# A change to a kernel

A Trainium2 kernel in raw Bass. Each change is traced through the code before it is run; then its result is given, and at the end why.

## The inputs

The reference program's inputs, by name, type and shape:

~~~text
x: float32 [16, 256, 256]
ctx_1024: float32 [16, 256, 256]
L0_attn_w_qkv: float32 [256, 768]
L0_attn_w_o: float32 [256, 256]
L0_xattn_Wq: float32 [256, 256]
L0_xattn_bq: float32 [256]
L0_xattn_Wk: float32 [256, 256]
L0_xattn_bk: float32 [256]
L0_xattn_Wv: float32 [256, 256]
L0_xattn_bv: float32 [256]
L0_xattn_Wo: float32 [256, 256]
L0_xattn_bo: float32 [256]
L0_ffn_w_gate: int32 [768, 256]
L0_ffn_w_up: int32 [768, 256]
L0_ffn_w_down: int32 [256, 768]
~~~

## The kernel

This version passes the check below. Parts that the changes do not touch are left out, as marked.

~~~python
from contextlib import ExitStack
import concourse.bass as bass
from concourse import mybir
P = 128
SEQS, SEQ, D = 16, 256, 256
HEADS, HD = 16, 16
HIDDEN = 768
TT = SEQ // P
DK = D // P
HK = HIDDEN // P
PAIRS = HEADS // 2
SLOT = P // 2
TERMS = 3 * HD
VW = 32
VSTEP = 20
VCOLS = HEADS * VSTEP + VW - VSTEP
EPS = 1e-5
MASKED = -1e30
# ... lines 19 to 21 left out
WEIGHTS = ["sq", "sk", "sv", "so", "cq", "ck", "cv", "co"]
BUFFERS = ("s0", "s1", "c0", "c1")
BLOCKS = {"q": ("hi", "hi", "lo"), "k": ("lo", "hi", "hi")}
BANKS = 3
# ... lines 26 to 31 stand in the diff
WEIGH_AT = {"s": (3, 4, 7, 9), "c": (3, 4, 7, 8)}
PLACES = {
    ("split", "x"): ("s", -12.55), ("project", "sq"): ("s", -10.2), ("project", "sk"): ("s", -5.1), ("value", "sv"): ("s", -2.3),
    ("maxima", "s"): ("s", 7.8), ("normalise", "s", 0): ("s", 20.5), ("normalise", "s", 1): ("s", 20.51), ("turn", "s"): ("s", 21.5),
# ... lines 36 to 42 left out
ELSEWHERE = {
    ("split", "x"): {0: -4.6, 1: -7.55, 2: -8.5, 12: -13.6, 15: -6.6}, ("project", "sq"): {0: -2.3, 1: -5.3, 2: -6.3, 15: -4.5},
    ("project", "sk"): {0: -1.3, 1: -3.3, 2: -4.3, 15: -3.3}, ("value", "sv"): {0: -0.3, 1: -3.3, 15: -2.2},
    ("transpose", "x1"): {0: 24.65, 1: 24.65, 15: 24.65}, ("project", "cq"): {0: 25.7, 1: 25.7, 14: 28.9, 15: 25.7},
    ("transpose", "x2"): {13: 26.65, 14: 26.65, 15: 24.65}, ("gate", "", 0): {13: 28.7, 14: 27.7, 15: 24.7},
    ("up", "", 0): {12: 30.8, 13: 28.75, 14: 27.75, 15: 24.72}, ("gate", "", 1): {12: 30.85, 13: 29.7, 14: 28.7, 15: 24.75},
    ("up", "", 1): {0: 31.55, 13: 29.75, 14: 28.75, 15: 25.75}, ("gate", "", 2): {12: 32.6, 13: 30.7, 14: 29.7, 15: 25.8},
# ... lines 50 to 55 stand in the diff
        at.append((t, len(at), step))
# ... lines 57 to 62 stand in the diff
                put(t0 + pair + 0.1, "scores", kind, n, pair)
                put(t0 + LAG + pair + 0.2, "exps", kind, n, pair)
                if kind == "s":
                    put(t0 + pair + 0.3, "mask", kind, n, pair)
            for w in range(4):
                put(t0 + LAG + WEIGH_AT[kind][w], "weigh", kind, n, w)
    for place, (kind, offset) in PLACES.items():
# ... lines 70 to 80 stand in the diff
STAGE = {(kind, n): stage_of(kind, n) for kind in "sc" for n in range(SEQS)}
BUFFER = {(kind, n): kind + str(n % 2) for kind, n in STAGE}
BUFFER["s", 2], BUFFER["c", SEQS - 2], BUFFER["c", SEQS - 1] = "c1", "s0", "s1"
IN_ORDER = sorted(STAGE, key=STAGE.get)
USED_BEFORE = {}
for at, stage in enumerate(IN_ORDER):
    USED_BEFORE[stage] = next((other for other in reversed(IN_ORDER[:at]) if BUFFER[other] == BUFFER[stage]), None)
def signals(step):
    kind, what, n, i = step
    out = {}
    if kind in BANKED:
        out["made"] = 1
        out[drained_by(step)] = 1
    if kind in ("transpose", "project", "turn", "gate"):
# ... lines 95 to 110 stand in the diff
            out["masked"] = 1
    if kind == "weigh":
        out["summed"] = out["unweighed"] = 1
    if kind == "split":
        out["split"] = 1
        out["loaded_" + what] = 16
    if kind == "norm":
        out["stats"] = out["normed"] = 1
        if what == "y":
            out[f"stored{n % ROWS}"] = 16
        if what == "s":
            out[f"loaded_rows{n % ROWS}"] = 16
    if (kind, what) == ("transpose", "x1"):
        out["residual"] = 1
# ... lines 125 to 153 stand in the diff
    stack = ExitStack()
    with stack:
        def sb(name, shape, dt=f32):
            return stack.enter_context(nc.sbuf_tensor(name, shape, dt))
# ... lines 158 to 161 left out
        ident = sb("ident", [P, P])
# ... lines 163 to 165 left out
        b_vo = sb("b_vo", [P, 2, D])
        half = sb("half", [P, 2])
        stacks = {w + b: sb(f"stack_{w}{b}", [P, PAIRS, SEQ], f32r) for b in BUFFERS for w in "qk"}
        values = {b: sb("values_" + b, [P, TT, VCOLS]) for b in BUFFERS}
        landed = {w: sb("landed_" + w, [P, DK, SEQ]) for w in ("x", "ctx")}
        t_hi = {w: sb("t_hi_" + w, [P, DK, SEQ], f32r) for w in ("x", "ctx", "x1", "x2")}
        t_lo = {w: sb("t_lo_" + w, [P, DK, SEQ], f32r) for w in ("x", "ctx", "x1", "x2")}
        rows = [sb(f"rows{b}", [P, TT, D]) for b in range(ROWS)]
        p_hi = [sb(f"p_hi{b}", [P, 2, SEQ], f32r) for b in range(2)]
        p_lo = [sb(f"p_lo{b}", [P, 2, SEQ], f32r) for b in range(2)]
        probs = sb("probs", [P, PROBS, 2, 2 * SEQ])
        o_un = sb("o_un", [P, 4, SEQ])
        o_tok = sb("o_tok", [P, TT, D])
# ... lines 179 to 185 stand in the diff
        h_lo = sb("h_lo", [P, HK, SEQ], f32r)
        tanh = sb("tanh", [P, 2, SEQ])
        hidden = [sb(f"hidden{b}", [P, 2, SEQ]) for b in range(2)]
        bn = sb("bn", [P, 2, 6])
# ... lines 190 to 205 stand in the diff
        def flat(t):
            return t[:].rearrange("p a b c -> p (a b c)") if len(t.shape) == 4 else t[:].rearrange("p a b -> p (a b)")
        w_hi2, w_lo2 = flat(w_hi), flat(w_lo)
        WCOLS = DK * D
        flat_probs = flat(probs)
# ... lines 211 to 223 stand in the diff
        def token_rows(dram, n):
            return dram.rearrange("(n t p) d -> n p t d", t=TT, p=P)[n]
        def bank_of(step):
# ... lines 227 to 270 stand in the diff
                        row = s * SLOT + TERMS
                        sp.dma_start(stacks["q" + BUFFER[what, n]][row:row + 1, :, :].bitcast(f32),
                                     max_t[s * PAIRS:(s + 1) * PAIRS, :].bitcast(f32)).then_inc(sem[f"max_sent{STAGE[what, n] % 2}"], 16)
                if (kind, what) == ("weigh", "s") and i == 0:
# ... lines 275 to 281 stand in the diff
                    sp.dma_start(token_rows(out, n), rows[n % ROWS][:]).then_inc(sem[f"stored{n % ROWS}"], 16)
            for b in range(ROWS):
                sp.wait_ge(sem[f"stored{b}"], TOTAL[f"stored{b}"])
        @block.tensor
        def _(pe):
            def split_matmuls(dst, lhs, rhs):
                terms = [(l, r, k) for k in range(DK) for l, r in ((lhs[0], rhs[0]), (lhs[1], rhs[0]), (lhs[0], rhs[1]))]
# ... lines 289 to 296 stand in the diff
                    if held:
                        pe.wait_ge(sem[drained_by(held)], AFTER[held, drained_by(held)])
                if kind == "transpose":
                    pe.wait_ge(sem["normed"], AFTER[("norm", {"x1": "s", "x2": "c"}[what], n, 0), "normed"])
                    for k in range(DK):
                        for tt in range(TT):
                            last = nc.tensor.transpose(two(bank)[:, k, tt * P:(tt + 1) * P],
                                                       rows[n % ROWS][:, tt, k * P:(k + 1) * P], ident[:])
                    last.then_inc(sem["made"], 1)
                if kind in ("project", "value"):
                    src = {"s": "x", "c": "ctx"}[what[0]] if what != "cq" else "x1"
                    if src == "x1":
                        pe.wait_ge(sem["drained"], AFTER[("transpose", "x1", n, 0), "drained"])
# ... lines 310 to 316 stand in the diff
                        if kind == "project":
                            last = split_matmuls(two(bank)[:, m, :],
                                                 [lambda k, w_=w_: w_[:, w, k, cols] for w_ in (w_hi, w_lo)],
                                                 [lambda k, t_=t_: t_[src][:, k, :] for t_ in (t_hi, t_lo)])
                        else:
                            last = split_matmuls(two(bank)[:, m, :],
                                                 [lambda k, t_=t_: t_[src][:, k, cols] for t_ in (t_hi, t_lo)],
                                                 [lambda k, w_=w_: w_[:, w, k, :] for w_ in (w_hi, w_lo)])
                    last.then_inc(sem["made"], 1)
                if kind in ("scores", "exps"):
                    q, k = (stacks[w + BUFFER[what, n]] for w in "qk")
                if kind == "scores":
                    if i == 0:
# ... lines 330 to 354 stand in the diff
                if kind == "exps":
# ... lines 356 to 368 stand in the diff
                    v = values[BUFFER[what, n]]
                    if i == 0:
                        made = ("value", what + "v", n, 0)
                        pe.wait_ge(sem[drained_by(made)], AFTER[made, drained_by(made)])
                    ready = "masked" if what == "s" else "exps"
                    pe.wait_ge(sem[ready], AFTER[("exps", what, n, 2 * i + 1), ready])
                    if AHEAD[step, "unweighed"]:
                        pe.wait_ge(sem["unweighed"], AHEAD[step, "unweighed"])
                    for kt in range(TT):
                        first = P if (kt == 1 and what == "s") else 0
                        for c in range(4):
                            head = 4 * i + c
                            weighed = probs[:, PAIR_AT["exps", what, n, 2 * i + c // 2], c % 2, kt * SEQ:(kt + 1) * SEQ - first]
                            last = nc.tensor.matmul(summed[c * VW:(c + 1) * VW, i % 2, first:SEQ],
                                                    v[:, kt, head * VSTEP:head * VSTEP + VW], weighed,
# ... lines 384 to 397 stand in the diff
                    for g in range(4):
                        last = nc.tensor.transpose(bank[:, g * P:(g + 1) * P], o_un[:, g, i * P:(i + 1) * P], ident[:])
                    last.then_inc(sem["made"], 1)
                if kind == "turn":
                    pe.wait_ge(sem["drained"], AFTER[("normalise", what, n, 1), "drained"])
                    for k in range(DK):
                        for tt in range(TT):
                            last = nc.tensor.transpose(two(bank)[:, k, tt * P:(tt + 1) * P], o_tok[:, tt, k * P:(k + 1) * P], ident[:])
                    last.then_inc(sem["made"], 1)
# ... lines 407 to 413 stand in the diff
                        last = split_matmuls(two(bank)[:, m, :],
                                             [lambda k, t_=t_: t_[:, k, tok] for t_ in (o_hi, o_lo)],
                                             [lambda k, w_=w_: w_[:, w, k, :] for w_ in (w_hi, w_lo)])
                    last.then_inc(sem["made"], 1)
# ... lines 418 to 424 stand in the diff
                            for part in (t_hi["x2"], t_lo["x2"]):
                                last = nc.tensor.matmul(two(bank)[:, c, :], gate_up[:, int(kind == "up"), k, h * P:(h + 1) * P], part[:, k, :],
                                                        start=(k == 0 and part is t_hi["x2"]), stop=(k == DK - 1 and part is t_lo["x2"]))
                    last.then_inc(sem["made"], 1)
                if kind == "down":
                    pe.wait_ge(sem["hidden"], AFTER[("up", "", n, KK - 1), "hidden"])
                    for m in range(TT):
                        tok = slice(m * P, (m + 1) * P)
                        for k in range(HK):
                            for part in (h_hi, h_lo):
                                last = nc.tensor.matmul(two(bank)[:, m, :], part[:, k, tok], down_w[:, k, :],
                                                        start=(k == 0 and part is h_hi), stop=(k == HK - 1 and part is h_lo))
# ... lines 437 to 448 stand in the diff
                    act.wait_ge(sem["made"], AFTER[step, "made"])
                    dst = o_hi if kind == "turn" else t_hi[what]
                    nc.scalar.activation(flat(dst), bank, ACT.Identity).then_inc(sem["high"], 1)
                if kind == "project":
                    place = PLACE[step]
                    act.wait_ge(sem["made"], AFTER[step, "made"])
# ... lines 455 to 458 left out
                    dst = p_hi[place % 2]
                    if what[0] == "s":
                        nc.scalar.activation(flat(dst), bank, ACT.Identity).then_inc(sem["high"], 1)
                    else:
                        first = 0 if what == "cq" else 2
# ... lines 464 to 486 stand in the diff
                    if GATE_AT[step]:
                        before = GATES[GATE_AT[step] - 1]
                        act.wait_ge(sem["drained"], AFTER[before, "drained"])
                    nc.scalar.activation(flat(tanh), bank, ACT.Tanh, scale=0.5 * QSCALE).then_inc(sem["high"], 1)
        @block.vector
        def _(dve):
            own = [0]
            def settle(ins):
# ... lines 495 to 511 stand in the diff
                    bank = bank_of(step)
                if kind in ("transpose", "turn"):
                    dve.wait_ge(sem["high"], AFTER[step, "high"])
                    hi, lo = (o_hi, o_lo) if kind == "turn" else (t_hi[what], t_lo[what])
                    nc.vector.tensor_tensor(flat(lo), bank, flat(hi).bitcast(f32), ALU.subtract).then_inc(sem["drained"], 1)
                if kind == "project":
                    dve.wait_ge(sem["high"], AFTER[step, "high"])
                    hi, lo = p_hi[PLACE[step] % 2], p_lo[PLACE[step] % 2]
                    if what[0] == "s":
                        nc.vector.tensor_tensor(flat(lo), bank, flat(hi).bitcast(f32), ALU.subtract).then_inc(sem["drained"], 1)
                    else:
                        first = 0 if what == "cq" else 2
                        for m in range(2):
                            last = nc.vector.scalar_tensor_tensor(out=lo[:, m, :], in0=two(bank)[:, m, :], scalar=b_qk[:, first + m:first + m + 1],
                                                                  in1=hi[:, m, :].bitcast(f32), op0=ALU.add, op1=ALU.subtract)
                        last.then_inc(sem["drained"], 1)
# ... lines 528 to 534 stand in the diff
                                            b_vo[:, 0, :].rearrange("p (h d) -> p h d", h=HEADS).unsqueeze(1).broadcast_to([P, TT, HEADS, HD]),
                                            ALU.add).then_inc(sem["drained"], 1)
                if (kind, what) == ("scores", "c") or kind == "mask":
# ... lines 538 to 556 stand in the diff
                    settle(nc.vector.reciprocal(inv[:, i, :], heads[:, :, HD]))
                    nc.vector.tensor_tensor(o_tok[:, i, :].rearrange("p (h d) -> p h d", d=HD), heads[:, :, 0:HD],
                                            inv[:, i, :].unsqueeze(2).broadcast_to([P, HEADS, HD]), ALU.mult).then_inc(sem["drained"], 1)
                if kind == "output":
                    mine = rows[n % ROWS]
                    dve.wait_ge(sem["made"], AFTER[step, "made"])
# ... lines 563 to 565 left out
                    else:
                        dve.wait_ge(sem["residual"], AFTER[("transpose", "x1", n, 0), "residual"])
                    nc.vector.tensor_tensor(flat(mine), bank, flat(mine), ALU.add).then_inc(sem["drained"], 1)
                if kind == "gate":
                    at = GATE_AT[step]
                    dve.wait_ge(sem["high"], AFTER[step, "high"])
                    if at >= 2:
                        freed = ("up",) + GATES[at - 2][1:]
                        dve.wait_ge(sem["hidden"], AFTER[freed, "hidden"])
                    nc.vector.scalar_tensor_tensor(out=flat(hidden[at % 2]), in0=flat(tanh), scalar=1.0, in1=bank,
                                                   op0=ALU.add, op1=ALU.mult).then_inc(sem["drained"], 1)
                if kind == "up":
                    gate = ("gate",) + step[1:]
                    mine = flat(hidden[GATE_AT[gate] % 2])
                    dve.wait_ge(sem["made"], AFTER[step, "made"])
                    dve.wait_ge(sem["drained"], AFTER[gate, "drained"])
                    nc.vector.tensor_tensor(mine, bank, mine, ALU.mult).then_inc(sem["drained"], 1)
                if kind == "down":
                    mine = flat(rows[n % ROWS])
                    dve.wait_ge(sem["made"], AFTER[step, "made"])
                    nc.vector.scalar_tensor_tensor(out=mine, in0=bank, scalar=0.5 * QSCALE ** 3, in1=mine,
                                                   op0=ALU.mult, op1=ALU.add).then_inc(sem["drained"], 1)
                if kind == "norm":
                    added = ("down", "", n, 0) if what == "y" else ("output", what, n, 0)
                    dve.wait_ge(sem["drained"], AFTER[added, "drained"])
                    nc.vector.bn_stats(bn[:, 0, :], rows[n % ROWS][:, 0, :])
                    settle(nc.vector.bn_stats(bn[:, 1, :], rows[n % ROWS][:, 1, :]))
                    nc.vector.bn_aggr(moments[what][:, 0, :], bn[:, 0, :])
# ... lines 594 to 625 stand in the diff
                    if n:
                        for reader in READERS[what]:
                            done = reader + (n - 1, 0)
                            pool.wait_ge(sem["made"], AFTER[done, "made"])
# ... lines 630 to 638 stand in the diff
                    nc.gpsimd.affine_select(out=blocks, in_=blocks, compare_op=ALU.is_ge, fill=0.0, base=0,
                                            pattern=[[0, 2], [0, 2], [1, P]], channel_multiplier=-1).then_inc(sem["masked"], 1)
                if kind == "up":
                    gate = ("gate",) + step[1:]
                    mine = flat(hidden[GATE_AT[gate] % 2])
                    hi, lo = (t[:, 2 * i:2 * i + 2, :].rearrange("p a b -> p (a b)") for t in (h_hi, h_lo))
                    pool.wait_ge(sem["drained"], AFTER[step, "drained"])
                    if n:
                        down = ("down", "", n - 1, 0)
                        pool.wait_ge(sem["made"], AFTER[down, "made"])
                    settle(nc.gpsimd.tensor_copy(hi, mine))
                    nc.gpsimd.tensor_tensor(lo, mine, hi.bitcast(f32), ALU.subtract).then_inc(sem["hidden"], 1)
                if kind == "norm":
                    mine, mo = rows[n % ROWS], moments[what]
                    pool.wait_ge(sem["stats"], AFTER[step, "stats"])
# ... lines 654 to 659 left out
                    last.then_inc(sem["normed"], 1)
# ... lines 661 to 664 left out
                    pool.wait_ge(sem["made"], AFTER[step, "made"])
                    nc.gpsimd.tensor_tensor(mine[:], mine[:], b_vo[:, 1, :].unsqueeze(1).broadcast_to([P, TT, D]),
                                            ALU.add).then_inc(sem["residual"], 1)
def _constants():
    import numpy as np
    row = np.arange(P)
    mask = np.where(row[None, :] > row[:, None], MASKED, 0.0).astype(np.float32)
    return np.eye(P, dtype=np.float32), mask
# ... lines 673 to 687 left out
    weights = np.stack([rows(m) for m in mats], 1).reshape(P, -1)
    gate_up = np.stack([rows(a["L0_ffn_w_gate"].T), rows(a["L0_ffn_w_up"].T)], 1).reshape(P, -1)
    down = rows(a["L0_ffn_w_down"].T).reshape(P, -1)
    eye, mask = _constants()
    bias_qk = np.concatenate([by_dimension(a["L0_xattn_b" + n]).reshape(2, P).T for n in "qk"], 1)
    bias_vo = np.broadcast_to(np.stack([a["L0_xattn_bv"], a["L0_xattn_bo"]])[None], (P, 2, D))
# ... lines 694 to 706 left out
~~~

## The check

Each version is built for the chip and then run in the instruction-level simulator with its race detector on. The run must end, and the outputs must be finite and agree with the reference within bounds. A version can fail by a data race, a semaphore race, a deadlock, NaN or inf, wrong values, a read of memory that it has not written, or a refusal by the build. The simulator fills memory that was never written with NaN and refuses most reads of bytes that still belong to an earlier tile.

## Change 1, to the kernel above

~~~diff
--- before.py
+++ after.py
@@ -26,6 +26,8 @@
 PROBS = 3
 ROWS = 5
 KK = HK // 2
+LOTS = 8
+CASTS_AT = 6.4
 LAG = 11
 SELF_AT = {0: 0, 1: 8, 2: 16, **{n: 22 + 16 * (n - 2) for n in range(3, SEQS - 1)}, SEQS - 1: 222}
 CROSS_AT = {**{n: 30 + 16 * n for n in range(SEQS - 4)}, 12: 230, 13: 238, 14: 246, 15: 254}
@@ -50,6 +52,7 @@
     ("up", "", 2): {3: 33.9, 13: 31.75, 14: 29.75, 15: 25.85}, ("down", ""): {1: 35.9, 13: 32.9, 14: 30.9, 15: 26.9},
     ("norm", "y"): {13: 32.95, 14: 30.95, 15: 26.95}, ("split", "ctx"): {12: -10.55, 14: -10.4, 15: -10.6}, ("normalise", "s", 0): {14: 20.4},
 }
+LATER = {"act": {}, "dve": {"transpose": 0.62, "project": 0.62, "turn": 0.62, "gate": 0.62, "up": 0.62}, "pool": {}, "sp": {}}
 def schedule():
     at = []
     def put(t, *step):
@@ -57,6 +60,8 @@
     starts = {"s": SELF_AT, "c": CROSS_AT}
     for order, name in enumerate(WEIGHTS):
         put(-9 + order / 10 if order < 3 else -0.2 + order / 100, "prepare", name, 0, 0)
+    for lot in range(LOTS):
+        put(CASTS_AT + lot / 10, "cast", "", lot, 0)
     for kind in "sc":
         for n, t0 in starts[kind].items():
             for pair in range(PAIRS):
@@ -70,11 +75,17 @@
         for n, t0 in starts[kind].items():
             part = place[2] if len(place) == 3 else 0
             put(t0 + ELSEWHERE.get(place, {}).get(n, offset), place[0], place[1], n, part)
-    return [step for _, _, step in sorted(at)]
-STEPS = schedule()
+    orders = {"pe": [step for _, _, step in sorted(at)]}
+    for engine, later in LATER.items():
+        orders[engine] = [step for _, _, step in sorted((t + later.get(step[0], 0), m, step) for t, m, step in at)]
+    return orders
+ORDERS = schedule()
+STEPS = ORDERS["pe"]
 BANKED = ("maxima", "normalise", "turn", "output", "project", "value", "transpose", "gate", "up", "down")
 def drained_by(step):
     return "drained_act" if step[:2] == ("value", "sv") else "drained"
+def prepared_by(weight):
+    return "prepared" if weight in FIRST_WEIGHTS else "prepared_later"
 def stage_of(kind, n):
     begins = sorted([(t, "s", m) for m, t in SELF_AT.items()] + [(t, "c", m) for m, t in CROSS_AT.items()])
     return [b[1:] for b in begins].index((kind, n))
@@ -95,16 +106,10 @@
         out["high"] = 1
     if kind == "project":
         out["stacked_" + what[1] + BUFFER[what[0], n]] = 96
-    if kind == "scores":
-        out["row_max"] = 1
-        if what == "c":
-            out["scores"] = 1
-    if kind == "mask":
-        out["scores"] = 1
+    if kind == "mask" or (kind, what) == ("scores", "c"):
+        out["scores"] = out["row_max"] = 1
     if kind == "maxima":
         out[f"max_sent{STAGE[what, n] % 2}"] = 32
-        if what == "s":
-            out["gathered"] = 1
     if kind == "exps":
         out["logits"] = out["exps"] = 1
         if what == "s":
@@ -125,29 +130,53 @@
     if kind == "up":
         out["hidden"] = 1
     if kind == "prepare":
-        out["prepared"] = 1
+        out["weight_high"] = 1
+        out["prepared" if what in FIRST_WEIGHTS else "prepared_later"] = 1
+    if kind == "cast":
+        out["ffn_made"] = 1
     return out
+FIRST_WEIGHTS = WEIGHTS[:3]
 NAMES = sorted({name for step in STEPS for name in signals(step)})
+RAISED_BY = {"made": "pe", "scores": "pe", "logits": "pe", "summed": "pe", "high": "act", "exps": "act", "unweighed": "act", "drained_act": "act",
+             "weight_high": "act", "drained": "dve", "row_max": "dve", "stats": "dve", "prepared": "dve", "prepared_later": "pool",
+             "masked": "pool", "split": "pool", "normed": "pool", "residual": "pool", "hidden": "pool", "ffn_made": "pool"}
 def marks():
-    after, ahead, total = {}, {}, {name: 0 for name in NAMES}
-    for step in STEPS:
-        for name in NAMES:
+    after, ahead, total = {}, {}, {}
+    for name in NAMES:
+        total[name] = 0
+        for step in ORDERS[RAISED_BY.get(name, "sp")]:
             ahead[step, name] = total[name]
-        for name, by in signals(step).items():
-            total[name] += by
-            after[step, name] = total[name]
+            by = signals(step).get(name, 0)
+            if by:
+                total[name] += by
+                after[step, name] = total[name]
     return after, ahead, total
 AFTER, AHEAD, TOTAL = marks()
 BANK_OF = {step: i % BANKS for i, step in enumerate(s for s in STEPS if s[0] in BANKED)}
 HELD = [s for s in STEPS if s[0] in BANKED]
 HOLDER = {step: HELD[i - BANKS] if i >= BANKS else None for i, step in enumerate(HELD)}
-ONES = {"ks0": 2, "ks1": 4, "kc1": 6, "kc0": 8, "values": 12}
+ONES = 2 * 16 * len(BUFFERS)
 PROJECTS = [s for s in STEPS if s[0] == "project"]
 PLACE = {step: i for i, step in enumerate(PROJECTS)}
 GATES = [s for s in STEPS if s[0] == "gate"]
 GATE_AT = {step: i for i, step in enumerate(GATES)}
 READERS = {"x": (("project", "sq"), ("project", "sk"), ("value", "sv")), "ctx": (("project", "ck"), ("value", "cv"))}
-PAIR_AT = {step: i % PROBS for i, step in enumerate(s for s in STEPS if s[0] == "exps")}
+EXPS = [s for s in STEPS if s[0] == "exps"]
+PAIR_AT = {step: i % PROBS for i, step in enumerate(EXPS)}
+SCORES = [s for s in STEPS if s[0] == "scores"]
+EARLY = sum(STEPS.index(s) < STEPS.index(EXPS[0]) for s in SCORES)
+LATE = sum(STEPS.index(s) < STEPS.index(SCORES[-1]) for s in EXPS)
+SIDE = {step: i % 2 if i < EARLY else 0 for i, step in enumerate(SCORES)}
+SIDE.update({step: (i - LATE) % 2 if i >= LATE else 1 for i, step in enumerate(EXPS)})
+SIDE_USED = {}
+for at, step in enumerate(SCORES):
+    SIDE_USED[step] = next((other for other in reversed(SCORES[:at]) if SIDE[other] == SIDE[step]), None)
+for at, step in enumerate(EXPS):
+    SIDE_USED[step] = next((other for other in reversed(EXPS[:at]) if SIDE[other] == SIDE[step]), None)
+    if SIDE_USED[step] is None:
+        SIDE_USED[step] = next((other for other in reversed(SCORES) if SIDE[other] == SIDE[step]), None)
+def reduced(scores):
+    return ("mask",) + scores[1:] if scores[1] == "s" else scores
 def decoder_layer(nc, x, xt, ctxt, weights, w_gate_up, w_down, bias_qk, bias_vo, ident_in, mask_in, out):
     f32, f32r, bf16, i32 = mybir.dt.float32, mybir.dt.float32r, mybir.dt.bfloat16, mybir.dt.int32
     ALU, ACT, AX = mybir.AluOpType, mybir.ActivationFunctionType, mybir.AxisListType.X
@@ -179,7 +208,6 @@
         o_hi = sb("o_hi", [P, DK, SEQ], f32r)
         o_lo = sb("o_lo", [P, DK, SEQ], f32r)
         row_max = sb("row_max", [P, 2, 3, HEADS])
-        late_max = sb("late_max", [P, 2, HEADS])
         max_t = sb("max_t", [HEADS, SEQ], f32r)
         inv = sb("inv", [P, 2, HEADS])
         h_hi = sb("h_hi", [P, HK, SEQ], f32r)
@@ -190,16 +218,15 @@
         moments = {w: sb("moments_" + w, [P, TT, 2]) for w in ("s", "c", "y")}
         minus, ve, rstd, shift = (sb(name, [P, TT]) for name in ("minus", "ve", "rstd", "shift"))
         general = stack.enter_context(nc.psum_tensor("general", [P, BANKS, 512], f32))
-        score = stack.enter_context(nc.psum_tensor("score", [P, 2, 512], f32))
-        logit = stack.enter_context(nc.psum_tensor("logit", [P, 2, 512], f32))
+        sides = [stack.enter_context(nc.psum_tensor(name, [P, 2, 512], f32)) for name in ("score", "logit")]
         summed = stack.enter_context(nc.psum_tensor("summed", [P, 2, SEQ], f32))
         sem = {name: stack.enter_context(nc.semaphore(name)) for name in NAMES}
-        lots = WEIGHTS + ["small", "bias_vo", "mask"] + [f"ffn{n}" for n in range(8)]
+        lots = WEIGHTS + ["small", "bias_vo", "mask"] + [f"ffn{n}" for n in range(LOTS)]
         arrived = {name: stack.enter_context(nc.semaphore("arrived_" + name)) for name in lots}
-        weight_high = stack.enter_context(nc.semaphore("weight_high"))
         consts_made = stack.enter_context(nc.semaphore("consts_made"))
+        ones_set = stack.enter_context(nc.semaphore("ones_set"))
         ones_made = stack.enter_context(nc.semaphore("ones_made"))
-        ffn_made = stack.enter_context(nc.semaphore("ffn_made"))
+        values_made = stack.enter_context(nc.semaphore("values_made"))
         dve_own = stack.enter_context(nc.semaphore("dve_own"))
         pool_own = stack.enter_context(nc.semaphore("pool_own"))
         block = stack.enter_context(nc.Block())
@@ -211,13 +238,13 @@
         weight_lot = {w: flat_probs[:, i * WCOLS:(i + 1) * WCOLS] for i, w in enumerate(WEIGHTS[:6])}
         weight_lot["cv"], weight_lot["co"] = flat(hidden[0]), flat(hidden[1])
         gu, dn = flat(gate_up), flat(down_w)
-        FFN_LOTS = [(flat(rows[1]), w_gate_up[:, 0:512], gu[:, 0:512]),
+        FFN_LOTS = [(flat(rows[0]), w_down[:, 512:1024], dn[:, 512:1024]),
+                    (flat(o_un), w_gate_up[:, 2048:3072], gu[:, 2048:3072]),
+                    (flat(o_tok), w_down[:, 0:512], dn[:, 0:512]),
+                    (flat(rows[1]), w_gate_up[:, 0:512], gu[:, 0:512]),
                     (flat(rows[2]), w_gate_up[:, 512:1024], gu[:, 512:1024]),
                     (flat(rows[3]), w_gate_up[:, 1024:1536], gu[:, 1024:1536]),
                     (flat(rows[4]), w_gate_up[:, 1536:2048], gu[:, 1536:2048]),
-                    (flat(o_un), w_gate_up[:, 2048:3072], gu[:, 2048:3072]),
-                    (flat(o_tok), w_down[:, 0:512], dn[:, 0:512]),
-                    (flat(rows[0]), w_down[:, 512:1024], dn[:, 512:1024]),
                     (flat(tanh), w_down[:, 1024:1536], dn[:, 1024:1536])]
         def feature_rows(dram, n):
             return dram.rearrange("(n p) c -> n p c", p=P)[n]
@@ -227,44 +254,52 @@
             return general[:, BANK_OF[step], :]
         def two(bank):
             return bank.rearrange("p (a b) -> p a b", a=2)
+        def landing(eng, what, n):
+            eng.dma_start(flat(landed[what]), feature_rows({"x": xt, "ctx": ctxt}[what], n)).then_inc(sem["loaded_" + what], 16)
         @block.sync
         def _(sp):
-            def landing(what, n):
-                sp.dma_start(flat(landed[what]), feature_rows({"x": xt, "ctx": ctxt}[what], n)).then_inc(sem["loaded_" + what], 16)
-            sp.dma_start(weight_lot["sq"], weights[:, 0:WCOLS]).then_inc(arrived["sq"], 16)
-            landing("x", 0)
-            for i, w in enumerate(WEIGHTS[1:3]):
-                sp.dma_start(weight_lot[w], weights[:, (i + 1) * WCOLS:(i + 2) * WCOLS]).then_inc(arrived[w], 16)
+            def weight(w):
+                at = WEIGHTS.index(w) * WCOLS
+                sp.dma_start(weight_lot[w], weights[:, at:at + WCOLS]).then_inc(arrived[w], 16)
+            weight("sq")
+            weight("sk")
             sp.dma_start(ident[:], ident_in).then_inc(arrived["small"], 16)
             sp.dma_start(b_qk[:], bias_qk).then_inc(arrived["small"], 16)
             sp.dma_start(tanh[:, 0, 0:P], mask_in).then_inc(arrived["mask"], 16)
-            for i, w in enumerate(WEIGHTS[3:]):
-                sp.dma_start(weight_lot[w], weights[:, (i + 3) * WCOLS:(i + 4) * WCOLS]).then_inc(arrived[w], 16)
-            sp.dma_start(b_vo[:], bias_vo).then_inc(arrived["bias_vo"], 16)
-            landing("ctx", 0)
-            for n, (lot, src, _) in enumerate(FFN_LOTS):
-                if n == len(FFN_LOTS) - 1:
-                    sp.wait_ge(consts_made, 1)
-                sp.dma_start(lot.bitcast(i32), src).then_inc(arrived[f"ffn{n}"], 16)
-            for step in STEPS:
+            for w in WEIGHTS[3:]:
+                weight(w)
+            for step in ORDERS["sp"]:
                 kind, what, n, i = step
                 if kind == "split" and n + 1 < SEQS:
                     sp.wait_ge(sem["split"], AFTER[step, "split"])
-                    landing(what, n + 1)
+                    landing(sp, what, n + 1)
                 if kind == "project":
-                    sp.wait_ge(sem["drained"], AFTER[step, "drained"])
                     place, b = PLACE[step] % 2, what[1] + BUFFER[what[0], n]
                     user = USED_BEFORE[what[0], n]
                     if user:
                         sp.wait_ge(sem["logits"], AFTER[("exps",) + user + (PAIRS - 1,), "logits"])
-                    elif what[1] == "k":
-                        sp.wait_ge(ones_made, ONES[b])
-                    for s in range(2):
-                        for blk, part in enumerate(BLOCKS[what[1]]):
-                            row = s * SLOT + blk * HD
-                            src = {"hi": p_hi, "lo": p_lo}[part][place]
-                            sp.dma_start(stacks[b][row:row + HD, :, :].bitcast(f32),
-                                         src[:, s, :].bitcast(f32)).then_inc(sem["stacked_" + b], 16)
+                    for part, tile, ready in (("hi", p_hi, "high"), ("lo", p_lo, "drained")):
+                        sp.wait_ge(sem[ready], AFTER[step, ready])
+                        for s in range(2):
+                            for blk in range(3):
+                                if BLOCKS[what[1]][blk] != part or (n, s, part) == (0, 1, "hi"):
+                                    continue
+                                row = s * SLOT + blk * HD
+                                sp.dma_start(stacks[b][row:row + HD, :, :].bitcast(f32),
+                                             tile[place][:, s, :].bitcast(f32)).then_inc(sem["stacked_" + b], 16)
+                if step == ("project", "sk", 0, 0):
+                    sp.wait_ge(ones_set, 1)
+                    for b in BUFFERS:
+                        for s in range(2):
+                            row = s * SLOT + TERMS
+                            sp.dma_start(stacks["k" + b][row:row + 1, :, :].bitcast(f32),
+                                         max_t[0:PAIRS, :].bitcast(f32)).then_inc(ones_made, 16)
+                    landing(sp, "ctx", 0)
+                    for m, (lot, src, _) in enumerate(FFN_LOTS):
+                        if m == len(FFN_LOTS) - 1:
+                            sp.wait_ge(consts_made, 1)
+                        sp.dma_start(lot.bitcast(i32), src).then_inc(arrived[f"ffn{m}"], 16)
+                    sp.dma_start(b_vo[:], bias_vo).then_inc(arrived["bias_vo"], 16)
                 if kind == "maxima":
                     sp.wait_ge(sem["drained"], AFTER[step, "drained"])
                     for s in range(2):
@@ -275,7 +310,7 @@
                     if n >= ROWS:
                         sp.wait_ge(sem[f"stored{n % ROWS}"], AFTER[("norm", "y", n - ROWS, 0), f"stored{n % ROWS}"])
                     else:
-                        sp.wait_ge(ffn_made, 1)
+                        sp.wait_ge(sem["ffn_made"], TOTAL["ffn_made"])
                     sp.dma_start(rows[n % ROWS][:], token_rows(x, n)).then_inc(sem[f"loaded_rows{n % ROWS}"], 16)
                 if (kind, what) == ("norm", "y"):
                     sp.wait_ge(sem["normed"], AFTER[step, "normed"])
@@ -289,8 +324,15 @@
                 for m, (l, r, k) in enumerate(terms):
                     last = nc.tensor.matmul(dst, l(k), r(k), start=(m == 0), stop=(m == len(terms) - 1))
                 return last
-            for step in STEPS:
+            for step in ORDERS["pe"]:
                 kind, what, n, i = step
+                if kind in ("scores", "mask", "exps"):
+                    side = sides[SIDE[("scores" if kind == "mask" else kind,) + step[1:]]]
+                    used = SIDE_USED.get(step)
+                    if used and used[0] == "scores":
+                        pe.wait_ge(sem["row_max"], AFTER[reduced(used), "row_max"])
+                    if used and used[0] == "exps":
+                        pe.wait_ge(sem["exps"], AFTER[used, "exps"])
                 if kind in BANKED:
                     bank = bank_of(step)
                     held = HOLDER[step]
@@ -310,7 +352,8 @@
                     else:
                         pe.wait_ge(sem["split"], AFTER[("split", src, n, 0), "split"])
                     if n == 0:
-                        pe.wait_ge(sem["prepared"], AFTER[("prepare", what, 0, 0), "prepared"])
+                        made = prepared_by(what)
+                        pe.wait_ge(sem[made], AFTER[("prepare", what, 0, 0), made])
                     w = WEIGHTS.index(what)
                     for m in range(2):
                         cols = slice(m * P, (m + 1) * P)
@@ -330,25 +373,23 @@
                         for w in "qk":
                             name = "stacked_" + w + BUFFER[what, n]
                             pe.wait_ge(sem[name], AFTER[("project", what + w, n, 0), name])
-                    if AHEAD[step, "row_max"]:
-                        pe.wait_ge(sem["row_max"], AHEAD[step, "row_max"])
                     for qt in range(TT):
                         for s in range(2):
                             part = slice(s * SLOT, s * SLOT + TERMS)
                             queries = q[part, i, qt * P:(qt + 1) * P]
                             if what == "c":
-                                last = nc.tensor.matmul(two(score[:, s, :])[:, qt, :], queries, k[part, i, :], start=True, stop=True)
+                                last = nc.tensor.matmul(two(side[:, s, :])[:, qt, :], queries, k[part, i, :], start=True, stop=True)
                             elif qt == 0:
-                                nc.tensor.matmul(score[:, s, 0:P], queries, k[part, i, 0:P], start=True, stop=False, skip_group_check=True)
+                                nc.tensor.matmul(side[:, s, 0:P], queries, k[part, i, 0:P], start=True, stop=False, skip_group_check=True)
                             else:
-                                nc.tensor.matmul(score[:, s, P:3 * P], queries, k[part, i, :], start=False, stop=False, skip_group_check=True)
+                                nc.tensor.matmul(side[:, s, P:3 * P], queries, k[part, i, :], start=False, stop=False, skip_group_check=True)
                     if what == "c":
                         last.then_inc(sem["scores"], 1)
                 if kind == "mask":
                     if (n, i) == (0, 0):
                         pe.wait_ge(consts_made, 1)
                     for s in range(2):
-                        diagonal = score[:, s, :].rearrange("p (a b c) -> p a b c", a=2, b=2)[:, :, 0, :]
+                        diagonal = side[:, s, :].rearrange("p (a b c) -> p a b c", a=2, b=2)[:, :, 0, :]
                         last = nc.tensor.matmul(diagonal, ident_bf[:], causal[:].unsqueeze(1).broadcast_to([P, 2, P]),
                                                 start=False, stop=True, skip_group_check=True)
                     last.then_inc(sem["scores"], 1)
@@ -356,13 +397,12 @@
                     if i == 0:
                         name = f"max_sent{STAGE[what, n] % 2}"
                         pe.wait_ge(sem[name], AFTER[("maxima", what, n, 0), name])
-                    if AHEAD[step, "exps"]:
-                        pe.wait_ge(sem["exps"], AHEAD[step, "exps"])
+                        pe.wait_ge(ones_made, ONES)
                     for kt in range(TT):
                         for s in range(2):
                             part = slice(s * SLOT, s * SLOT + TERMS + 1)
                             first = P if (kt == 1 and what == "s") else 0
-                            last = nc.tensor.matmul(logit[:, s, kt * SEQ:(kt + 1) * SEQ - first], k[part, i, kt * P:(kt + 1) * P],
+                            last = nc.tensor.matmul(side[:, s, kt * SEQ:(kt + 1) * SEQ - first], k[part, i, kt * P:(kt + 1) * P],
                                                     q[part, i, first:SEQ], start=True, stop=True)
                     last.then_inc(sem["logits"], 1)
                 if kind == "weigh":
@@ -384,14 +424,10 @@
                                                     start=(kt == 0), stop=(kt == 1), skip_group_check=True)
                     last.then_inc(sem["summed"], 1)
                 if kind == "maxima":
-                    if what == "s":
-                        pe.wait_ge(sem["gathered"], AFTER[step, "gathered"])
-                    else:
-                        pe.wait_ge(sem["row_max"], AFTER[("scores", what, n, PAIRS - 1), "row_max"])
+                    pe.wait_ge(sem["row_max"], AFTER[reduced(("scores", what, n, PAIRS - 1)), "row_max"])
                     par = STAGE[what, n] % 2
-                    for qt in range(TT):
-                        src = late_max[:, par, :] if (what == "s" and qt == 1) else row_max[:, par, qt, :]
-                        last = nc.tensor.transpose(bank[0:HEADS, qt * P:(qt + 1) * P], src, ident[:])
+                    for place, part in enumerate((0, 1) if what == "c" else (0, 1, 0, 2)):
+                        last = nc.tensor.transpose(bank[0:HEADS, place * P:(place + 1) * P], row_max[:, par, part, :], ident[:])
                     last.then_inc(sem["made"], 1)
                 if kind == "normalise":
                     pe.wait_ge(sem["unweighed"], AFTER[("weigh", what, n, 3), "unweighed"])
@@ -407,7 +443,8 @@
                 if kind == "output":
                     pe.wait_ge(sem["drained"], AFTER[("turn", what, n, 0), "drained"])
                     if n == 0:
-                        pe.wait_ge(sem["prepared"], AFTER[("prepare", what + "o", 0, 0), "prepared"])
+                        made = prepared_by(what + "o")
+                        pe.wait_ge(sem[made], AFTER[("prepare", what + "o", 0, 0), made])
                     w = WEIGHTS.index(what + "o")
                     for m in range(TT):
                         tok = slice(m * P, (m + 1) * P)
@@ -418,7 +455,7 @@
                 if kind in ("gate", "up"):
                     pe.wait_ge(sem["drained"], AFTER[("transpose", "x2", n, 0), "drained"])
                     if n == 0:
-                        pe.wait_ge(ffn_made, 1)
+                        pe.wait_ge(sem["ffn_made"], TOTAL["ffn_made"])
                     for c in range(2):
                         h = 2 * i + c
                         for k in range(DK):
@@ -437,12 +474,15 @@
                     last.then_inc(sem["made"], 1)
         @block.scalar
         def _(act):
-            for step in STEPS:
+            landing(nc.scalar, "x", 0)
+            at = WEIGHTS.index("sv") * WCOLS
+            nc.scalar.dma_start(weight_lot["sv"], weights[:, at:at + WCOLS]).then_inc(arrived["sv"], 16)
+            for step in ORDERS["act"]:
                 kind, what, n, i = step
                 if kind == "prepare":
                     w = WEIGHTS.index(what)
                     act.wait_ge(arrived[what], 16)
-                    nc.scalar.copy(w_hi2[:, w * WCOLS:(w + 1) * WCOLS], weight_lot[what]).then_inc(weight_high, 1)
+                    nc.scalar.copy(w_hi2[:, w * WCOLS:(w + 1) * WCOLS], weight_lot[what]).then_inc(sem["weight_high"], 1)
                 if kind in BANKED:
                     bank = bank_of(step)
                 if kind in ("transpose", "turn"):
@@ -464,23 +504,32 @@
                         nc.scalar.activation(dst[:, 0, :], two(bank)[:, 0, :], ACT.Identity, bias=b_qk[:, first:first + 1])
                         nc.scalar.activation(dst[:, 1, :], two(bank)[:, 1, :], ACT.Identity,
                                              bias=b_qk[:, first + 1:first + 2]).then_inc(sem["high"], 1)
+                    if n == 0:
+                        act.wait_ge(sem["high"], AFTER[step, "high"])
+                        b = what[1] + BUFFER[what[0], n]
+                        for blk in range(3):
+                            if BLOCKS[what[1]][blk] == "hi":
+                                row = SLOT + blk * HD
+                                nc.scalar.dma_start(stacks[b][row:row + HD, :, :].bitcast(f32),
+                                                    dst[:, 1, :].bitcast(f32)).then_inc(sem["stacked_" + b], 16)
                 if (kind, what) == ("value", "sv"):
                     act.wait_ge(sem["made"], AFTER[step, "made"])
                     if n == 0:
-                        act.wait_ge(ones_made, ONES["values"])
+                        act.wait_ge(values_made, 1)
                     nc.scalar.copy(values[BUFFER["s", n]][:, :, 0:HEADS * VSTEP].rearrange("p t (h c) -> p t h c", c=VSTEP)[:, :, :, 0:HD],
                                    bank.rearrange("p (t h d) -> p t h d", t=TT, h=HEADS)).then_inc(sem["drained_act"], 1)
                 if kind == "weigh":
                     act.wait_ge(sem["summed"], AFTER[step, "summed"])
                     if (what, n, i) == ("s", 0, 0):
-                        act.wait_ge(ffn_made, 1)
+                        act.wait_ge(sem["ffn_made"], TOTAL["ffn_made"])
                     nc.scalar.copy(o_un[:, i, :], summed[:, i % 2, :]).then_inc(sem["unweighed"], 1)
                 if kind == "exps":
                     width = 2 * SEQ if what == "c" else SEQ + P
                     act.wait_ge(sem["logits"], AFTER[step, "logits"])
                     if (what, n, i) == ("s", 0, 0):
-                        act.wait_ge(sem["prepared"], TOTAL["prepared"])
-                    nc.scalar.activation(probs[:, PAIR_AT[step], :, 0:width], logit[:, :, 0:width], ACT.Exp,
+                        for made in ("prepared", "prepared_later"):
+                            act.wait_ge(sem[made], TOTAL[made])
+                    nc.scalar.activation(probs[:, PAIR_AT[step], :, 0:width], sides[SIDE[step]][:, :, 0:width], ACT.Exp,
                                          scale=CROSS_SCALE if what == "c" else SELF_SCALE).then_inc(sem["exps"], 1)
                 if kind == "gate":
                     act.wait_ge(sem["made"], AFTER[step, "made"])
@@ -495,17 +544,17 @@
                 own[0] += 1
                 ins.then_inc(dve_own, 1)
                 dve.wait_ge(dve_own, own[0])
-            for step in STEPS:
+            for step in ORDERS["dve"]:
                 kind, what, n, i = step
-                if step == ("scores", "s", 0, 0):
+                if step == ("project", "sq", 0, 0):
                     dve.wait_ge(arrived["small"], 32)
                     nc.vector.tensor_copy(ident_bf[:], ident[:])
                     dve.wait_ge(arrived["mask"], 16)
                     nc.vector.tensor_copy(causal[:], tanh[:, 0, 0:P]).then_inc(consts_made, 1)
-                if kind == "prepare":
+                if kind == "prepare" and what in FIRST_WEIGHTS:
                     w = WEIGHTS.index(what)
                     part = slice(w * WCOLS, (w + 1) * WCOLS)
-                    dve.wait_ge(weight_high, AFTER[step, "prepared"])
+                    dve.wait_ge(sem["weight_high"], AFTER[step, "weight_high"])
                     nc.vector.tensor_tensor(w_lo2[:, part], weight_lot[what], w_hi2[:, part].bitcast(f32),
                                             ALU.subtract).then_inc(sem["prepared"], 1)
                 if kind in BANKED:
@@ -528,7 +577,7 @@
                 if (kind, what) == ("value", "cv"):
                     dve.wait_ge(sem["made"], AFTER[step, "made"])
                     if n == 0:
-                        dve.wait_ge(ones_made, ONES["values"])
+                        dve.wait_ge(values_made, 1)
                         dve.wait_ge(arrived["bias_vo"], 16)
                     nc.vector.tensor_tensor(values[BUFFER["c", n]][:, :, 0:HEADS * VSTEP].rearrange("p t (h c) -> p t h c", c=VSTEP)[:, :, :, 0:HD],
                                             bank.rearrange("p (t h d) -> p t h d", t=TT, h=HEADS),
@@ -538,19 +587,20 @@
                     parts = 2 if what == "c" else 3
                     dve.wait_ge(sem["scores"], AFTER[step, "scores"])
                     dst = row_max[:, STAGE[what, n] % 2, 0:parts, :].rearrange("p q (s t) -> p s q t", s=2)[:, :, :, i]
-                    src = score[:, :, 0:512 if what == "c" else 3 * P].rearrange("p s (q k) -> p s q k", q=parts)
+                    src = sides[SIDE[("scores",) + step[1:]]][:, :, 0:512 if what == "c" else 3 * P].rearrange("p s (q k) -> p s q k", q=parts)
                     nc.vector.tensor_reduce(dst, src, AX, ALU.max, negate=True).then_inc(sem["row_max"], 1)
                 if kind == "maxima":
                     par = STAGE[what, n] % 2
-                    if what == "s":
-                        dve.wait_ge(sem["row_max"], AFTER[("scores", what, n, PAIRS - 1), "row_max"])
-                        nc.vector.tensor_tensor(late_max[:, par, :], row_max[:, par, 1, :], row_max[:, par, 2, :],
-                                                ALU.min).then_inc(sem["gathered"], 1)
                     dve.wait_ge(sem["made"], AFTER[step, "made"])
                     sent = f"max_sent{1 - par}"
                     if AHEAD[step, sent]:
                         dve.wait_ge(sem[sent], AHEAD[step, sent])
-                    nc.vector.tensor_copy(max_t[:], bank[0:HEADS, 0:SEQ]).then_inc(sem["drained"], 1)
+                    else:
+                        dve.wait_ge(ones_made, ONES)
+                    if what == "c":
+                        nc.vector.tensor_copy(max_t[:], bank[0:HEADS, 0:SEQ]).then_inc(sem["drained"], 1)
+                    else:
+                        nc.vector.tensor_tensor(max_t[:], bank[0:HEADS, 0:SEQ], bank[0:HEADS, SEQ:2 * SEQ], ALU.min).then_inc(sem["drained"], 1)
                 if kind == "normalise":
                     heads = bank.rearrange("p (h c) -> p h c", c=VW)
                     dve.wait_ge(sem["made"], AFTER[step, "made"])
@@ -594,32 +644,19 @@
                     nc.vector.bn_aggr(moments[what][:, 1, :], bn[:, 1, :]).then_inc(sem["stats"], 1)
         @block.gpsimd
         def _(pool):
-            own, ones_done = [0], [0]
+            own = [0]
             def settle(ins):
                 own[0] += 1
                 ins.then_inc(pool_own, 1)
                 pool.wait_ge(pool_own, own[0])
-            def ones(b):
-                for row in (SLOT // 2, SLOT + SLOT // 2):
-                    if ones_done[0]:
-                        pool.wait_ge(ones_made, ones_done[0])
-                    nc.gpsimd.memset(stacks[b][row:row + SLOT // 2, :, :].bitcast(f32), 1.0).then_inc(ones_made, 1)
-                    ones_done[0] += 1
-                pool.wait_ge(ones_made, ones_done[0])
-            def constants():
-                for b in ("ks1", "kc1", "kc0"):
-                    ones(b)
-                for b in BUFFERS:
-                    settle(nc.gpsimd.memset(values[b][:], 0.0))
-                    nc.gpsimd.memset(values[b][:, :, 0:HEADS * VSTEP].rearrange("p t (h c) -> p t h c", c=VSTEP)[:, :, :, HD:HD + 1],
-                                     1.0).then_inc(ones_made, 1)
-                for m, (lot, _, dst) in enumerate(FFN_LOTS):
-                    pool.wait_ge(arrived[f"ffn{m}"], 16)
-                    last = nc.gpsimd.tensor_copy(dst, lot.bitcast(i32))
-                last.then_inc(ffn_made, 1)
             settle(nc.gpsimd.memset(half[:], -0.5))
-            ones("ks0")
-            for step in STEPS:
+            nc.gpsimd.memset(max_t[:].bitcast(f32), 1.0).then_inc(ones_set, 1)
+            pool.wait_ge(ones_set, 1)
+            for b in BUFFERS:
+                settle(nc.gpsimd.memset(values[b][:], 0.0))
+                last = nc.gpsimd.memset(values[b][:, :, 0:HEADS * VSTEP].rearrange("p t (h c) -> p t h c", c=VSTEP)[:, :, :, HD:HD + 1], 1.0)
+            last.then_inc(values_made, 1)
+            for step in ORDERS["pool"]:
                 kind, what, n, i = step
                 if kind == "split":
                     pool.wait_ge(sem["loaded_" + what], AFTER[step, "loaded_" + what])
@@ -630,9 +667,16 @@
                     settle(nc.gpsimd.tensor_copy(flat(t_hi[what]), flat(landed[what])))
                     nc.gpsimd.tensor_tensor(flat(t_lo[what]), flat(landed[what]), flat(t_hi[what]).bitcast(f32),
                                             ALU.subtract).then_inc(sem["split"], 1)
-                    if (what, n) == ("x", 0):
-                        pool.wait_ge(sem["split"], AFTER[step, "split"])
-                        constants()
+                if kind == "prepare" and what not in FIRST_WEIGHTS:
+                    w = WEIGHTS.index(what)
+                    part = slice(w * WCOLS, (w + 1) * WCOLS)
+                    pool.wait_ge(sem["weight_high"], AFTER[step, "weight_high"])
+                    nc.gpsimd.tensor_tensor(w_lo2[:, part], weight_lot[what], w_hi2[:, part].bitcast(f32),
+                                            ALU.subtract).then_inc(sem["prepared_later"], 1)
+                if kind == "cast":
+                    lot, _, dst = FFN_LOTS[n]
+                    pool.wait_ge(arrived[f"ffn{n}"], 16)
+                    nc.gpsimd.tensor_copy(dst, lot.bitcast(i32)).then_inc(sem["ffn_made"], 1)
                 if kind == "exps" and what == "s":
                     pool.wait_ge(sem["exps"], AFTER[step, "exps"])
                     blocks = probs[:, PAIR_AT[step], :, :].rearrange("p s (a b) -> p s a b", a=2)[:, :, :, 0:P]
~~~

### Trace

1. The diff, hunk by hunk.
 - Constants: `LOTS = 8`, `CASTS_AT = 6.4`. `LATER` shifts dve steps by 0.62. `cast` steps are added. `schedule` returns one order per engine.
 - `prepared_by` splits `prepared` and `prepared_later`. `scores` and `row_max` are signalled by mask or cross-score steps. `gathered` is removed. `weight_high`, `ffn_made` move into `signals`.
 - `marks` counts along the raising engine's order. `ONES` becomes 128. `SIDE`, `SIDE_USED`, `reduced` are new.
 - `late_max` is removed. `score` and `logit` become `sides`. `ones_set` and `values_made` are new. `FFN_LOTS` is reordered.
 - sp: weights, ones rows by DMA from `max_t`, later FFN loads, stacked copies in hi and lo parts.
 - PE: waits from `SIDE_USED`, matmuls into `side`, four transposes for self maxima.
 - act: prologue DMAs, n = 0 hi copies for s = 1. dve: constants earlier, only three prepares, maxima merge by `min`. Pool: prologue memsets, later prepares, casts.

2. Space. PSUM banks: `general` 3, `score` 2, `logit` 2, `summed` 1, which is 8 as before. SBUF loses `late_max`, and nothing is added.

3. Ones rows. The loop runs 4 buffers × 2 slots × 16 = 128, equal to `ONES`. Rows 48 and 112 of each k stack get `max_t[0:PAIRS, :]`, which the pool memset fills before `ones_set`. The old memset also covered rows 49 to 63; does anything read them? Scores read `s * SLOT + TERMS` (48 rows) and exps 49 rows, so none is read unwritten. Does the first maxima overwrite `max_t` under the ones DMAs? For stage 0, `AHEAD[step, "max_sent1"]` is 0, so `dve.wait_ge(ones_made, ONES)` closes that.

4. Stacked copies. For n > 0 sp sends 4 hi blocks and 2 lo blocks, 6 × 16 = 96. For n = 0 sp skips `(0, 1, "hi")`, leaving 2 hi and 2 lo; act sends 2 hi with `row = SLOT + blk * HD` from `dst[:, 1, :]`. The sum is again 96, and the PE waits for the full count. Act waits on `high` before those DMAs, so they read finished data. The buffers s0 and c0 have no earlier user at n = 0. The reuse of `p_hi` rests on lines left out (455 to 458), not judged.

5. Preparation. `prepared` totals 3 and `prepared_later` 5. Exps (s,0,0) overwrites `probs` only after both totals. `cv` and `co` land in `hidden`, whose first gate write comes after act's exps and so after those totals.

6. Values. Each zero memset is settled before its ones memset; `last.then_inc(values_made, 1)` comes after four buffers. Pool cores may run apart between instructions, but each core works through its own share in order and completion joins all eight. Act and dve wait for `values_made` at n = 0.

7. FFN casts. Pool takes them at 6.4 to 7.1; sp issues the loads at ("project","sk",0,0), t = -1.3. The last lot waits for `consts_made`, which dve raises at its first project from DMAs sp issued in its prologue. Eight increments equal `TOTAL["ffn_made"]`. No cycle appears.

8. Sides, first trips. PE times come from `put(t0 + pair + 0.1, "scores", ...)`, `put(t0 + LAG + pair + 0.2, "exps", ...)` and `put(t0 + pair + 0.3, "mask", ...)`. With `SELF_AT` 0 → 0 and 1 → 8, scores indices 0 to 7 are at 0.1 to 7.1, and 8 to 11 at 8.1, 9.1, 10.1, 11.1. The first exps (s,0,0) is at 0 + 11 + 0 + 0.2 = 11.2. Cross scores start at 30, so `EARLY` = 12. Index 11, ("scores","s",1,3), gets side 11 % 2 = 1.

9. Which side does exps (s,0,0) take? `LATE` counts exps before the last scores at 261.1 and is large, so side 1. No earlier exps exists, so `SIDE_USED` falls back to the last of `SCORES` with side 1. From index 12 on every score has side 0, so this is index 11, ("scores","s",1,3).

10. What does PE wait for there? `pe.wait_ge(sem["row_max"], AFTER[reduced(used), "row_max"])` with `reduced` giving ("mask","s",1,3). In dve's order the masks raise `row_max` once each: 8 for sequence 0, then pairs 0 to 3 of sequence 1, so the value is 12.

11. Can it reach 12? Dve raises the twelfth after `dve.wait_ge(sem["scores"], AFTER[step, "scores"])`, which is 12 too. Self `scores` steps do not increment `scores`; the `if what == "c"` guards that. The increment comes from PE's own mask step (s,1,3), at 8 + 3 + 0.3 = 11.3. PE's order has exps (s,0,0) at 11.2 ahead of it, with no shift since `orders["pe"]` is the plain sort. At the wait PE has issued masks up to (s,1,2) at 10.3, so `scores` is 11 and `row_max` can be at most 11.

12. Could another increment fill it? `row_max` is raised only by the `tensor_reduce` under `(kind, what) == ("scores", "c") or kind == "mask"`, and no cross score has run by then. PE waits for dve, dve waits for a mask matmul behind PE's own wait. The cycle holds on every schedule.

13. Earlier reuse of sides: index 2 waits for mask (s,0,0), at 0.3, before 2.1; index 10 at 10.1 waits for mask index 8 at 8.3. Those pass. Index 12 at 12.1 would wait for index 10, also passed. Only the handover to exps is caught.

14. Tail. Exps[`LATE`] takes side 0 after the last scores, a cross one whose reduction needs no mask, so that handover would hold.

15. Maxima. Self places 0,1,0,2 give `min` of (0,0) and (1,2) over 512 columns. The two PSUM inputs of the `tensor_tensor` need a look: `bank[0:HEADS, 0:SEQ]` and `bank[0:HEADS, SEQ:2 * SEQ]` are both in PSUM. The Trainium skill's PSUM page says a VectorE instruction may take at most one tensor input from PSUM and that the second reads as zeros with no error. On the chip that would harm values. The page names no build refusal, and that instruction lies after the hang in the run.

16. Weighing. The deadlock at PE's exps (s,0,0) is certain. The double PSUM read is a second fault, which could surface first only if the builder refuses it, something no printed line shows. The forecast is a hang with PE at `row_max` ≥ 12 while dve waits for `scores` ≥ 12.

Verdict before the run: it deadlocks (chance of passing: 2 in 100).

### Result

The version was refused by the build.

~~~text
AssertionError: tensor_tensor: in0 and in1 cannot both be in PSUM; an instruction reads at most one non-scalar input from PSUM (copy one to SBUF first)
  line 748, in kernel: decoder_layer(nc, *args, y)
  line 540, in decoder_layer: @block.vector
  line 603, in _: nc.vector.tensor_tensor(max_t[:], bank[0:HEADS, 0:SEQ], bank[0:HEADS, SEQ:2 * SEQ], ALU.min).then_inc(sem["drained"], 1)
~~~

## Trying a fix

Step 15 found this: line 603's `tensor_tensor` takes `bank[0:HEADS, 0:SEQ]` and `bank[0:HEADS, SEQ:2 * SEQ]`, the in0 and in1 the message refuses; one half must pass through SBUF. The hang of steps 9 to 12 lies behind it; the early parity in `SIDE` needs turning.

~~~diff
--- before.py
+++ after.py
@@ -167,5 +167,5 @@
 EARLY = sum(STEPS.index(s) < STEPS.index(EXPS[0]) for s in SCORES)
 LATE = sum(STEPS.index(s) < STEPS.index(SCORES[-1]) for s in EXPS)
-SIDE = {step: i % 2 if i < EARLY else 0 for i, step in enumerate(SCORES)}
+SIDE = {step: (EARLY - 1 - i) % 2 if i < EARLY else 0 for i, step in enumerate(SCORES)}
 SIDE.update({step: (i - LATE) % 2 if i >= LATE else 1 for i, step in enumerate(EXPS)})
 SIDE_USED = {}
@@ -601,5 +601,6 @@
                         nc.vector.tensor_copy(max_t[:], bank[0:HEADS, 0:SEQ]).then_inc(sem["drained"], 1)
                     else:
-                        nc.vector.tensor_tensor(max_t[:], bank[0:HEADS, 0:SEQ], bank[0:HEADS, SEQ:2 * SEQ], ALU.min).then_inc(sem["drained"], 1)
+                        settle(nc.vector.tensor_copy(max_t[:], bank[0:HEADS, 0:SEQ]))
+                        nc.vector.tensor_tensor(max_t[:], bank[0:HEADS, SEQ:2 * SEQ], max_t[:].bitcast(f32), ALU.min).then_inc(sem["drained"], 1)
                 if kind == "normalise":
                     heads = bank.rearrange("p (h c) -> p h c", c=VW)
~~~

The minimum now reads one PSUM half and `max_t` in SBUF, with `settle` between write and read; rounding the first half early does not change the rounded minimum. Scores index 10 takes side 1, so the first exps waits for `row_max` 11, whose mask at 10.3 precedes 11.2. Index 12 waits for the mask at 11.3 before 12.1. The shifted dve order may still hide a cycle or race, yet passing is likelier than not. Chance of passing: 77 in 100.

The patched version passed the check.

The run confirms the two edits together: the build accepts the minimum and the run ends with outputs in bounds, though not on a chip. The patch cures both faults; neither hunk was tested alone. Each self maxima gains a second VectorE instruction and a `settle` wait. "one half must pass through SBUF" is too strong: the kernel before the change merged slices of `row_max` before transposing, so that only one PSUM input remained.

## Why change 1 failed

The Trainium skill's page on PSUM gives the limit that decides the case: a VectorE instruction may take at most one tensor input from PSUM. Before the change the `min` read two slices of `row_max` in SBUF, and the copy into `max_t` had one PSUM input.

The hang has its own rule: a wait must not stand ahead, in its engine's order, of an instruction that the awaited count needs. Before the change logits had banks of their own, so exps (s,0,0) did not wait for mask (s,1,3), which stands behind it in PE's order. It waited, through `max_sent`, only for masks that PE had already issued.

On a chip. The build refuses this version, so no program exists and nothing reaches a chip.

The trace in hindsight. Step 15 found the illegal operands but set them aside: "The page names no build refusal, and that instruction lies after the hang in the run." Step 16 then ranked the hang first because "no printed line shows" a refusal. It named a refusal by the builder as possible, but gave it too little weight against a hang that needs the program to run.

The placement in step 15 is also false: `("maxima", "s"): ("s", 7.8)` puts the first self maxima at 7.8. PE issues its transposes before its blocked wait at exps (s,0,0), 11.2, and dve's order has the minimum before its blocked wait at mask (s,1,3), 11.3, so the instruction lies before the hang. An operand rule can be tested as the instruction is created, before any semaphore wait takes effect. The assertion text was not printed beforehand, but the broken rule was.

The deadlock of steps 8 to 12 survives a recount, but the failing version was never run, because the build stopped first. The patched version does not have it: index 10 takes side 1, and PE waits for `row_max` 11, whose mask (s,1,2) it has issued at 10.3.

To carry over. When a change adds or alters a VectorE instruction with two tensor inputs, check that no more than one of them lies in PSUM. Rank a broken operand rule as a likely build refusal, ahead of any deadlock that needs the program to run.
